# Moving the layer-end and output normalisation from VectorE to ScalarE, with a GPSIMD-made shift

A Trainium2 kernel in raw Bass, reviewed for correctness before it was run.

## The reference

~~~python
import numpy as np
import jax
import jax.numpy as jnp
def _softmax(x, axis=-1):
    return jax.nn.softmax(x, axis=axis)
def _gelu(x):
    return jax.nn.gelu(x, approximate=True)
def _silu(x):
    return jax.nn.silu(x)
def _sigmoid(x):
    return jax.nn.sigmoid(x)
def _layernorm(x, axis=-1, eps=1e-05):
    m = jnp.mean(x, axis=axis, keepdims=True)
    v = jnp.var(x, axis=axis, keepdims=True)
    return (x - m) / jnp.sqrt(v + eps)
def _scatter_add(tgt, idx, src, axis=0):
    return tgt.at[idx].add(src)
def _segment_sum(src, seg, n):
    return jax.ops.segment_sum(src, seg, n)
kernel_name = 'mk_gnn_resnorm_d4_gnn_r8_c6932c'
def setup_inputs(seed: int=0):
    np.random.seed(seed)
    _w = jnp.asarray
    def _rec_inputs():
        import jax
        import jax.numpy as jnp
        _gk = jax.random.key(seed)
        x = -0.000202 + 1 * jax.random.normal(jax.random.fold_in(_gk, 1), (6250, 128), jnp.float32)
        _s = jax.random.randint(jax.random.fold_in(_gk, 2), (50000,), 0, 6250, jnp.int32)
        _d = jax.random.randint(jax.random.fold_in(_gk, 3), (50000,), 0, 6250, jnp.int32)
        _loop = jnp.arange(6250, dtype=jnp.int32)
        src = jnp.concatenate([_s, _d, _loop])
        dst = jnp.concatenate([_d, _s, _loop])
        _o = jnp.argsort(dst, stable=True)
        src = src[_o]
        dst = dst[_o]
        edge_attr_128 = -8.513e-05 + 0.999844 * jax.random.normal(jax.random.fold_in(_gk, 12), (106250, 128), jnp.float32)
        edge_weight = jax.random.uniform(jax.random.fold_in(_gk, 14), (106250,), jnp.float32, 0.0, 0.999999)
        return (x, src, dst, edge_attr_128, edge_weight)
    x, src, dst, edge_attr_128, edge_weight = _rec_inputs()
    def _L0_gnn_setup():
        import jax, jax.numpy as jnp
        import numpy as np
        N_NODES = 6250
        N_EDGES = 100000
        D_IN = 128
        D_OUT = 128
        key = jax.random.key(seed)
        ks = jax.random.split(key, 6)
        x = jax.random.normal(ks[0], (N_NODES, D_IN), dtype=jnp.float32)
        edge_src = jax.random.randint(ks[1], (N_EDGES,), 0, N_NODES)
        edge_dst = jax.random.randint(ks[2], (N_EDGES,), 0, N_NODES)
        edge_val = jax.random.uniform(ks[3], (N_EDGES,), dtype=jnp.float32)
        W = jax.random.normal(ks[4], (D_OUT, D_IN), dtype=jnp.float32) / np.sqrt(D_IN)
        b = jax.random.normal(ks[5], (D_OUT,), dtype=jnp.float32) * 0.01
        return {'x': x, 'edge_src': edge_src, 'edge_dst': edge_dst, 'edge_val': edge_val, 'W': W, 'b': b}
    _L0_gnn_all = _L0_gnn_setup()
    _L0_gnn_in = {k: v for k, v in _L0_gnn_all.items() if k in ('W', 'b')}
    del _L0_gnn_all
    def _L1_gnn_setup():
        import jax, jax.numpy as jnp
        import numpy as np
        N = 12500
        E = 200000
        D_IN = 128
        D_HID = 128
        def gcn_conv(x, src, dst, norm, W, b, n_nodes):
            h = x @ W
            msg = h[src] * norm[:, None]
            out = jax.ops.segment_sum(msg, dst, num_segments=n_nodes)
            return out + b
        def _prep_edges(edge_index, n_nodes):
            loops = jnp.arange(n_nodes, dtype=edge_index.dtype)
            src = jnp.concatenate([edge_index[0], loops])
            dst = jnp.concatenate([edge_index[1], loops])
            deg = jax.ops.segment_sum(jnp.ones_like(dst, dtype=jnp.float32), dst, num_segments=n_nodes)
            dinv = jnp.where(deg > 0, jax.lax.rsqrt(deg), 0.0)
            norm = dinv[src] * dinv[dst]
            return (src, dst, norm)
        key = jax.random.key(seed)
        k1, k2, k3, k4 = jax.random.split(key, 4)
        x = jax.random.normal(k1, (N, D_IN), dtype=jnp.float32)
        edge_index = jax.random.randint(k2, (2, E), 0, N, dtype=jnp.int64)
        s1 = 1.0 / np.sqrt(D_IN)
        s2 = 1.0 / np.sqrt(D_HID)
        W1 = jax.random.uniform(k3, (D_IN, D_HID), jnp.float32, -s1, s1)
        W2 = jax.random.uniform(k4, (D_HID, D_HID), jnp.float32, -s2, s2)
        b1 = jnp.zeros((D_HID,), jnp.float32)
        b2 = jnp.zeros((D_HID,), jnp.float32)
        return {'x': x, 'edge_index': edge_index, 'W1': W1, 'b1': b1, 'W2': W2, 'b2': b2}
    _L1_gnn_all = _L1_gnn_setup()
    _L1_gnn_in = {k: v for k, v in _L1_gnn_all.items() if k in ('W1', 'b1', 'W2', 'b2')}
    del _L1_gnn_all
    def _L2_gnn_setup():
        import jax, jax.numpy as jnp
        import numpy as np
        N_NODES = 2500
        N_EDGES = 80000
        D = 128
        EPS = 1e-05
        def _layernorm(x, g, b):
            mu = jnp.mean(x, axis=-1, keepdims=True)
            var = jnp.var(x, axis=-1, keepdims=True)
            return (x - mu) * jax.lax.rsqrt(var + EPS) * g + b
        key = jax.random.key(seed)
        ks = jax.random.split(key, 16)
        s = lambda fan_in: 1.0 / np.sqrt(fan_in)
        inp = {'h_V': jax.random.normal(ks[0], (N_NODES, D), jnp.float32), 'h_E': jax.random.normal(ks[1], (N_EDGES, D), jnp.float32), 'edge_idx': jax.random.randint(ks[2], (2, N_EDGES), 0, N_NODES, jnp.int64), 'W1': jax.random.uniform(ks[3], (3 * D, D), jnp.float32, -s(3 * D), s(3 * D)), 'b1': jnp.zeros((D,), jnp.float32), 'W2': jax.random.uniform(ks[4], (D, D), jnp.float32, -s(D), s(D)), 'b2': jnp.zeros((D,), jnp.float32), 'W3': jax.random.uniform(ks[5], (D, D), jnp.float32, -s(D), s(D)), 'b3': jnp.zeros((D,), jnp.float32), 'Wd1': jax.random.uniform(ks[6], (D, 4 * D), jnp.float32, -s(D), s(D)), 'bd1': jnp.zeros((4 * D,), jnp.float32), 'Wd2': jax.random.uniform(ks[7], (4 * D, D), jnp.float32, -s(4 * D), s(4 * D)), 'bd2': jnp.zeros((D,), jnp.float32), 'g1': jnp.ones((D,), jnp.float32), 'beta1': jnp.zeros((D,), jnp.float32), 'g2': jnp.ones((D,), jnp.float32), 'beta2': jnp.zeros((D,), jnp.float32)}
        return inp
    _L2_gnn_all = _L2_gnn_setup()
    _L2_gnn_in = {k: v for k, v in _L2_gnn_all.items() if k in ('W1', 'b1', 'W2', 'b2', 'W3', 'b3', 'Wd1', 'bd1', 'Wd2', 'bd2', 'g1', 'beta1', 'g2', 'beta2')}
    del _L2_gnn_all
    def _L3_gnn_setup():
        import jax, jax.numpy as jnp
        import numpy as np
        N = 6250
        D = 128
        E = 100000
        key = jax.random.key(seed)
        k1, k2, k3, k4 = jax.random.split(key, 4)
        x = jax.random.normal(k1, (N, D), dtype=jnp.float32)
        W = jax.random.normal(k2, (2 * D, D), dtype=jnp.float32) * (1.0 / np.sqrt(D))
        edge_src = jax.random.randint(k3, (E,), 0, N, dtype=jnp.int32)
        edge_dst = jax.random.randint(k4, (E,), 0, N, dtype=jnp.int32)
        edge_val = jnp.ones((E,), dtype=jnp.float32)
        return {'x': x, 'W': W, 'edge_src': edge_src, 'edge_dst': edge_dst, 'edge_val': edge_val}
    _L3_gnn_all = _L3_gnn_setup()
    _L3_gnn_in = {k: v for k, v in _L3_gnn_all.items() if k in ('W',)}
    del _L3_gnn_all
    return {'x': x, 'src': src, 'dst': dst, 'edge_attr_128': edge_attr_128, 'edge_weight': edge_weight, 'L0_gnn_W': _L0_gnn_in['W'], 'L0_gnn_b': _L0_gnn_in['b'], 'L1_gnn_W1': _L1_gnn_in['W1'], 'L1_gnn_b1': _L1_gnn_in['b1'], 'L1_gnn_W2': _L1_gnn_in['W2'], 'L1_gnn_b2': _L1_gnn_in['b2'], 'L2_gnn_W1': _L2_gnn_in['W1'], 'L2_gnn_b1': _L2_gnn_in['b1'], 'L2_gnn_W2': _L2_gnn_in['W2'], 'L2_gnn_b2': _L2_gnn_in['b2'], 'L2_gnn_W3': _L2_gnn_in['W3'], 'L2_gnn_b3': _L2_gnn_in['b3'], 'L2_gnn_Wd1': _L2_gnn_in['Wd1'], 'L2_gnn_bd1': _L2_gnn_in['bd1'], 'L2_gnn_Wd2': _L2_gnn_in['Wd2'], 'L2_gnn_bd2': _L2_gnn_in['bd2'], 'L2_gnn_g1': _L2_gnn_in['g1'], 'L2_gnn_beta1': _L2_gnn_in['beta1'], 'L2_gnn_g2': _L2_gnn_in['g2'], 'L2_gnn_beta2': _L2_gnn_in['beta2'], 'L3_gnn_W': _L3_gnn_in['W']}
def reference(x, src, dst, edge_attr_128, edge_weight, L0_gnn_W, L0_gnn_b, L1_gnn_W1, L1_gnn_b1, L1_gnn_W2, L1_gnn_b2, L2_gnn_W1, L2_gnn_b1, L2_gnn_W2, L2_gnn_b2, L2_gnn_W3, L2_gnn_b3, L2_gnn_Wd1, L2_gnn_bd1, L2_gnn_Wd2, L2_gnn_bd2, L2_gnn_g1, L2_gnn_beta1, L2_gnn_g2, L2_gnn_beta2, L3_gnn_W):
    import jax
    import jax.numpy as jnp
    def _L0_gnn_ref(x, edge_src, edge_dst, edge_val, W, b):
        import jax, jax.numpy as jnp
        import numpy as np
        N_NODES = 6250
        N_EDGES = 100000
        D_IN = 128
        D_OUT = 128
        msgs = edge_val[:, None] * x[edge_src]
        h = jax.ops.segment_sum(msgs, edge_dst, num_segments=N_NODES)
        out = jnp.einsum('nd,od->no', h, W) + b
        return jax.nn.relu(out)
    def _L1_gnn_ref(x, edge_index, W1, b1, W2, b2):
        import jax, jax.numpy as jnp
        import numpy as np
        N = 12500
        E = 200000
        D_IN = 128
        D_HID = 128
        def gcn_conv(x, src, dst, norm, W, b, n_nodes):
            h = x @ W
            msg = h[src] * norm[:, None]
            out = jax.ops.segment_sum(msg, dst, num_segments=n_nodes)
            return out + b
        def _prep_edges(edge_index, n_nodes):
            loops = jnp.arange(n_nodes, dtype=edge_index.dtype)
            src = jnp.concatenate([edge_index[0], loops])
            dst = jnp.concatenate([edge_index[1], loops])
            deg = jax.ops.segment_sum(jnp.ones_like(dst, dtype=jnp.float32), dst, num_segments=n_nodes)
            dinv = jnp.where(deg > 0, jax.lax.rsqrt(deg), 0.0)
            norm = dinv[src] * dinv[dst]
            return (src, dst, norm)
        n_nodes = x.shape[0]
        src, dst, norm = _prep_edges(edge_index, n_nodes)
        h = gcn_conv(x, src, dst, norm, W1, b1, n_nodes)
        h = jax.nn.relu(h)
        out = gcn_conv(h, src, dst, norm, W2, b2, n_nodes)
        return out
    def _L2_gnn_ref(h_V, h_E, edge_idx, W1, b1, W2, b2, W3, b3, Wd1, bd1, Wd2, bd2, g1, beta1, g2, beta2):
        import jax, jax.numpy as jnp
        import numpy as np
        N_NODES = 2500
        N_EDGES = 80000
        D = 128
        EPS = 1e-05
        def _layernorm(x, g, b):
            mu = jnp.mean(x, axis=-1, keepdims=True)
            var = jnp.var(x, axis=-1, keepdims=True)
            return (x - mu) * jax.lax.rsqrt(var + EPS) * g + b
        src_idx, tgt_idx = (edge_idx[0], edge_idx[1])
        n = h_V.shape[0]
        h_EV = jnp.concatenate([h_E, h_V[src_idx], h_V[tgt_idx]], axis=-1)
        h = jax.nn.relu(h_EV @ W1 + b1)
        h = jax.nn.relu(h @ W2 + b2)
        h_message = h @ W3 + b3
        msg_sum = jax.ops.segment_sum(h_message, tgt_idx, num_segments=n)
        cnt = jax.ops.segment_sum(jnp.ones((h_message.shape[0],), h_message.dtype), tgt_idx, num_segments=n)
        dh = msg_sum / cnt[:, None]
        h_V = _layernorm(h_V + dh, g1, beta1)
        dh = jax.nn.relu(h_V @ Wd1 + bd1) @ Wd2 + bd2
        h_V = _layernorm(h_V + dh, g2, beta2)
        return h_V
    def _L3_gnn_ref(x, W, edge_src, edge_dst, edge_val):
        import jax, jax.numpy as jnp
        import numpy as np
        N = 6250
        D = 128
        E = 100000
        n = x.shape[0]
        msgs = edge_val[:, None] * x[edge_dst]
        h1 = jax.ops.segment_sum(msgs, edge_src, num_segments=n)
        degree = jax.ops.segment_sum(edge_val, edge_src, num_segments=n)
        h1 = h1 / (degree[:, None] + 1e-06)
        h = jnp.concatenate([x, h1], axis=1)
        return h @ W
    edge_index = jnp.stack([src, dst])
    x = _layernorm(x + _L0_gnn_ref(x, src, dst, edge_weight, L0_gnn_W, L0_gnn_b), axis=-1)
    x = _layernorm(x + _L1_gnn_ref(x, edge_index, L1_gnn_W1, L1_gnn_b1, L1_gnn_W2, L1_gnn_b2), axis=-1)
    x = _layernorm(x + _L2_gnn_ref(x, edge_attr_128, edge_index, L2_gnn_W1, L2_gnn_b1, L2_gnn_W2, L2_gnn_b2, L2_gnn_W3, L2_gnn_b3, L2_gnn_Wd1, L2_gnn_bd1, L2_gnn_Wd2, L2_gnn_bd2, L2_gnn_g1, L2_gnn_beta1, L2_gnn_g2, L2_gnn_beta2), axis=-1)
    x = _layernorm(x + _L3_gnn_ref(x, L3_gnn_W, src, dst, edge_weight), axis=-1)
    return x
_drawn_inputs = setup_inputs
def setup_inputs(seed=0):
    import zlib
    import numpy as np
    out = dict(_drawn_inputs(seed))
    spreads = {'L1_gnn_b1': (0.0, 0.1),
     'L1_gnn_b2': (0.0, 0.1),
     'L2_gnn_b1': (0.0, 0.8),
     'L2_gnn_b2': (0.0, 0.487),
     'L2_gnn_b3': (0.0, 0.1),
     'L2_gnn_bd1': (0.0, 0.387),
     'L2_gnn_bd2': (0.0, 0.1),
     'L2_gnn_g1': (1.0, 0.2),
     'L2_gnn_beta1': (0.0, 0.1),
     'L2_gnn_g2': (1.0, 0.2),
     'L2_gnn_beta2': (0.0, 0.1)}
    factors = {'edge_attr_128': 8.0, 'L0_gnn_b': 8.0, 'L2_gnn_W1': 2.884}
    for name, (base, spread) in spreads.items():
        noise = np.random.default_rng([zlib.crc32(name.encode()), seed]).standard_normal(out[name].shape)
        drawn = base * np.exp(spread * noise) if base else spread * noise
        out[name] = jnp.asarray(drawn.astype(out[name].dtype))
    for name, factor in factors.items():
        out[name] = (out[name] * factor).astype(out[name].dtype)
    return out
~~~

## The kernel before

This version passed the check below.

Parts that the change does not touch are left out, as marked.

~~~python
import concourse.bass as bass
from concourse import mybir
from contextlib import ExitStack
P = 128
N_NODES = 6250
N_EDGES = 106250
BLOCKS = -(-N_NODES // P)
NODES = BLOCKS * P
GROUP = 7
GROUPS = BLOCKS // GROUP
SPAN = GROUP * P
HALF = 8
BATCH = 4
ITERATIONS = -(-N_EDGES // (P * HALF * 2))
CHUNKS = ITERATIONS * HALF * 2
EDGES = CHUNKS * P
CHUNKS_AHEAD = CHUNKS + 2 * HALF
STEPS = CHUNKS // BATCH
WIDE = NODES + P
ROW = P + 1
EPS = 1e-5
TABLES = BATCH
ZERO_PARTS = 10
ZERO_COLS = WIDE * ROW // P // ZERO_PARTS
def gnn_program(nc, x, edge_attr_t, first_dst, dst_t, src_t, weight_t, w0_t, w1, w2, e_w1, e_w2, e_w3,
                e_wd1, e_wd2, w_last, row_vectors, e_b1, e_b2, e_bd1, out):
    f32, bf16, i32, u32 = mybir.dt.float32, mybir.dt.bfloat16, mybir.dt.int32, mybir.dt.uint32
    ALU = mybir.AluOpType
    ACT = mybir.ActivationFunctionType
    AX = mybir.AxisListType
    ds = bass.ds
    with ExitStack() as ctx:
        def sb(name, shape, dt=f32):
            return ctx.enter_context(nc.sbuf_tensor(name, shape, dt))
        def sem(name):
            return ctx.enter_context(nc.semaphore(name))
        def dram(name, shape, dt=f32):
            return nc.dram_tensor(name, shape, dt, kind="Internal").ap()
# ... lines 39 to 46 left out
        X = sb("X", [P, BLOCKS, P])
# ... lines 48 to 63 left out
        WL = sb("WL", [P, 2, P])
# ... lines 65 to 84 left out
        def in_space(at, *shape):
            n = shape[0] * shape[1]
            return space[:, at:at + n].rearrange("p (a b) -> p a b", b=shape[1])
        G, Gw, O, Win = ([in_space((2 * n + b) * HALF * P, HALF, P) for b in range(2)] for n in range(4))
        turned_rows = [space[:, (6 * HALF * P + n * SPAN // 2):(6 * HALF * P + (n + 1) * SPAN // 2)].bitcast(bf16)
                       .rearrange("p (a b) -> p a b", b=P) for n in range(3)]
        PQ = in_space(0, GROUP, 2 * P)
        HD = in_space(0, 4, SPAN)
        SG = in_space(0, TABLES, GROUP * ROW)
        S1 = acc[:, 0:GROUP * ROW]
        IX = [sb(f"IX{b}", [P, HALF], i32) for b in range(2)]
        rows3 = [sb(f"rows3{b}", [3, HALF * P], bf16) for b in range(2)]
        OT = [sb(f"OT{b}", [P, BATCH, P]) for b in range(2)]
        ET = [sb(f"ET{b}", [P, BATCH, P]) for b in range(2)]
# ... lines 99 to 103 left out
        R = [sb(f"R{b}", [P, BATCH, ROW]) for b in range(2)]
        RX = [sb(f"RX{b}", [P, BATCH], i32) for b in range(2)]
        stage = sb("stage", [P, SPAN])
        firstF = stage[0:1, 0:CHUNKS]
        A = sb("A", [P, GROUP, P])
        V = sb("V", [P, GROUP, P])
        T = sb("T", [P, GROUP, P])
        TX = sb("TX", [P, GROUP, P])
        XT = sb("XT", [P, SPAN])
        HT = V[:].rearrange("p a b -> p (a b)")
        repeats = HT[:, 0:CHUNKS]
        low_bits, high_bits = XT[:, 0:CHUNKS], HT[:, 0:CHUNKS]
        dstF = TX[:].rearrange("p a b -> p (a b)")[:, 0:CHUNKS]
        stats = [sb(f"stats{n}", [P, GROUP, 6]) for n in range(2)]
        mv = [sb(f"mv{n}", [P, GROUP, 2]) for n in range(2)]
        var = [sb(f"var{n}", [P, GROUP]) for n in range(2)]
        rstd = [sb(f"rstd{n}", [P, GROUP]) for n in range(2)]
        rstd_dinv = sb("rstd_dinv", [P, GROUP])
        degree = sb("degree", [P, GROUP])
        per_degree = sb("per_degree", [P, GROUP])
        minus_half = sb("minus_half", [P, BLOCKS])
        B = sb("B", [P, GROUP, P])
        ps = ctx.enter_context(nc.psum_tensor("ps", [P, 8, 512], f32))
        N_LOADS = 17 + 10
        loaded = sem("loaded")
        made_iota = sem("made_iota")
        dve_step = sem("dve_step")
        setup_bc = sem("setup_bc")
        setup_dloc = sem("setup_dloc")
        setup_tr = sem("setup_tr")
        setup_ev = sem("setup_ev")
        rows_out = sem("rows_out")
        zeroed = sem("zeroed")
        gate = {n: sem(f"gate_{n}") for n in ("pool", "act", "dve", "sp")}
        idx_ready = [[sem(f"idx_ready{k}{b}") for b in range(2)] for k in range(4)]
        gathered = [[sem(f"gathered{k}{b}") for b in range(2)] for k in range(4)]
# ... lines 140 to 146 left out
        row_index = sem("row_index")
        acc_clear = sem("acc_clear")
        counted = sem("counted")
        count_out = sem("count_out")
        count_in = sem("count_in")
        deg_made = sem("deg_made")
        root_made = sem("root_made")
        acc_staged = [sem(f"acc_staged{s}") for s in range(4)]
        product = [sem(f"product{s}") for s in range(5)]
        product_read = [sem(f"product_read{s}") for s in range(5)]
        var_ready = [sem(f"var_ready{s}") for s in range(6)]
        root_ready = [sem(f"root_ready{s}") for s in range(6)]
        x_kept = {s: sem(f"x_kept{s}") for s in (2, 3)}
        t_ready = [sem(f"t_ready{s}") for s in range(5)]
        t_stored = [sem(f"t_stored{s}") for s in range(5)]
        turned = [sem(f"turned{s}") for s in range(5)]
        acc_set = [sem(f"acc_set{s}") for s in range(5)]
        pq_product = sem("pq_product")
        pq_ready = sem("pq_ready")
        pq_stored = sem("pq_stored")
        pad_stored = sem("pad_stored")
        e_loaded = [sem(f"e_loaded{b}") for b in range(2)]
        q_loaded = [sem(f"q_loaded{b}") for b in range(2)]
        e_positions = sem("e_positions")
        ot_made = sem("ot_made")
# ... lines 172 to 216 left out
        class Steps:
# ... lines 218 to 225 left out
            def wait(self, back):
                n = self.base + self.k - back
                self.eng.wait_ge(dve_step, n if self.i is None else self.i * self.per + n)
            def enter(self, i, per, start=0):
                self.base += self.k - start * per
# ... lines 231 to 237 left out
        def _(sp):
            SP = mybir.EngineType.SP
# ... lines 240 to 248 left out
            ]:
                sp.dma_start(tile, source).then_inc(loaded, 16)
            for v in range(10):
                sp.dma_start(vec[:, v, :], row_vectors[v:v + 1, :].broadcast_to([P, P])).then_inc(loaded, 16)
# ... lines 253 to 265 left out
            sp.wait_ge(count_out, 16)
            sp.dma_start(count[:], count_row_d.rearrange("(b p) -> p b", p=P), allow_slow_non_contiguous=True).then_inc(count_in, 16)
            def store_groups(s, table, ready):
                rows = table[0:NODES, :].rearrange("(b p) d -> p b d", p=P)
                with sp.Fori(0, GROUPS) as g:
                    sp.wait_ge(ready, g + 1)
                    sp.dma_start(rows[:, ds(g * GROUP, GROUP), :], T[:]).then_inc(t_stored[s], 16)
            store_groups(0, table1, t_ready[0])
            store_groups(1, table2, t_ready[1])
# ... lines 275 to 307 left out
            store_groups(3, table_x, t_ready[3])
            sp.wait_ge(t_stored[3], 16 * GROUPS)
            def load_last(i, b):
                c = i * 2 * HALF + b * HALF
# ... lines 312 to 335 left out
            sp.wait_ge(out_stored, 16 * GROUPS)
        @block.gpsimd
        def _(pool):
            nc.gpsimd.iota(iotaI, pattern=[[1, P]], base=0, channel_multiplier=0).then_inc(made_iota, 1)
            nc.gpsimd.iota(iopI[:], pattern=[[0, 1]], base=0, channel_multiplier=1).then_inc(made_iota, 1)
            nc.gpsimd.memset(zeros[:], 0.0).then_inc(made_iota, 1)
            nc.gpsimd.memset(acc[:], 0.0).then_inc(made_iota, 1)
            nc.gpsimd.memset(count_row[:], 0.0).then_inc(made_iota, 1)
            nc.gpsimd.memset(minus_half[:], -0.5).then_inc(made_iota, 1)
            nc.gpsimd.memset(srcI[:, CHUNKS:CHUNKS_AHEAD], 0).then_inc(made_iota, 1)
            pool.wait_ge(made_iota, 7)
            pool.wait_ge(loaded, 16 * N_LOADS)
            def gather_half(k, table, used, i, b):
                pool.wait_ge(idx_ready[k][b], i + 1)
                if used is not None:
                    pool.wait_ge(used[b], i)
                elif not (type(i) is int and i == 0):
                    pool.wait_ge(h1_product, i * 4 + (2 * b - 2))
                pool.sem_inc(gate["pool"], 1)
                for j in range(HALF):
                    pool.indirect_dma_start(
                        G[b][:, j, :], None, table,
                        bass.IndirectOffsetOnAxis(ap=IX[b][:, j:j + 1].bitcast(u32), axis=0),
                    ).then_inc(gathered[k][b], 16)
            def gathers(k, table, used):
                for b in range(2):
                    gather_half(k, table, used, 0, b)
                with pool.Fori(1, ITERATIONS) as i:
                    for b in range(2):
                        gather_half(k, table, used, i, b)
            def rsqrt(s, n, z):
                pool.wait_ge(var_ready[s], n + 1)
                nc.gpsimd.tensor_tensor(rstd[z][:], var[z][:], minus_half[:, 0:GROUP], ALU.pow).then_inc(root_ready[s], 1)
            def rsqrts(s, first):
                with pool.Fori(first, GROUPS) as g:
                    rsqrt(s, g, 0)
            gathers(0, x, scaled)
            rsqrt(0, 0, 0)
            pool.wait_ge(deg_made, 1)
            nc.gpsimd.tensor_tensor(dinv[:], dinv[:], minus_half[:], ALU.pow).then_inc(root_made, 1)
            rsqrts(0, 1)
            pool.wait_ge(t_stored[0], 16 * GROUPS)
            gathers(1, table1, summed[1])
            pool.wait_ge(t_stored[1], 16 * GROUPS)
            gathers(2, table2, summed[2])
            rsqrts(2, 0)
            pool.wait_ge(acc_staged[2], GROUPS)
            nc.gpsimd.memset(acc[:], 0.0).then_inc(acc_clear, 1)
            pool.wait_ge(pq_stored, 32 * GROUPS)
            gathers(3, table_p, None)
            rsqrt(3, 0, 0)
            def mlp_part(g):
                rsqrt(3, g + 1, 0)
                rsqrt(4, g * 2, 1)
                rsqrt(4, g * 2 + 1, 1)
            with pool.Fori(0, GROUPS - 1) as g:
                mlp_part(g)
            rsqrt(4, 2 * GROUPS - 2, 1)
            rsqrt(4, 2 * GROUPS - 1, 1)
            pool.wait_ge(zeroed, 16 * TABLES * ZERO_PARTS)
            with pool.Fori(0, ITERATIONS * 2) as i:
                for q in range(2):
                    t = i * 2 + q
                    pool.wait_ge(r_ready, t + 1)
                    for j in range(BATCH):
                        pool.wait_ge(scattered[j], t * 16)
                        pool.sem_inc(gate["pool"], 1)
                        pool.indirect_dma_start(
                            sums_d[j],
                            bass.IndirectOffsetOnAxis(ap=RX[q][:, j:j + 1].bitcast(u32), axis=0),
                            R[q][:, j, :], None, compute_op=ALU.add,
                        ).then_inc(scattered[j], 16)
                    pool.sem_inc(r_free, 1)
            rsqrts(5, 0)
        @block.scalar
        def _(act):
            act.wait_ge(made_iota, 7)
            act.wait_ge(loaded, 16 * N_LOADS)
            def indices(k, b, i):
                nc.scalar.copy(IX[b][:], srcI[:, ds(i * 2 * HALF + b * HALF, HALF)]).then_inc(idx_ready[k][b], 1)
            def indices_ahead(k):
                for b in range(2):
                    indices(k, b, 0)
                with act.Fori(0, ITERATIONS) as i:
                    for b in range(2):
                        act.wait_ge(gathered[k][b], i * (16 * HALF) + 16 * HALF)
                        act.sem_inc(gate["act"], 1)
                        indices(k, b, i + 1)
            for b in range(2):
                indices(0, b, 0)
            with act.Fori(0, ITERATIONS) as i:
                for b in range(2):
                    act.wait_ge(gathered[0][b], i * (16 * HALF) + 16 * HALF)
                    act.sem_inc(gate["act"], 1)
                    indices(0, b, i + 1)
                    act.wait_ge(summed[0][b], i)
                    act.sem_inc(gate["act"], 1)
                    for j in range(HALF):
                        last = nc.scalar.activation(Gw[b][:, j, :], G[b][:, j, :], ACT.Copy,
                                                    scale=wt[:, ds(i * 2 * HALF + b * HALF + j, 1)])
                    last.then_inc(scaled[b], 1)
            def set_acc(s, g):
                act.wait_ge(turned[s], g + 1)
                act.sem_inc(gate["act"], 1)
                nc.scalar.copy(acc_group(g), bank(2, 2)[:, 0:SPAN]).then_inc(acc_set[s], 1)
            def stage_group(s, g):
                act.wait_ge(product[s], g)
                act.sem_inc(gate["act"], 1)
                nc.scalar.copy(stage[:], acc_group(g)).then_inc(acc_staged[s], 1)
            def keep_x(s, g):
                act.wait_ge(t_ready[s], g + 1)
                act.sem_inc(gate["act"], 1)
                nc.scalar.copy(x_group(g), T[:]).then_inc(x_kept[s], 1)
            def all_added(k):
                for b in range(2):
                    act.wait_ge(added[k][b], ITERATIONS)
            all_added(0)
            stage_group(0, 0)
            stage_group(0, 1)
            set_acc(0, 0)
            with act.Fori(1, GROUPS - 1) as g:
                stage_group(0, g + 1)
# ... lines 458 to 481 left out
            with act.Fori(0, GROUPS - 1) as g:
                stage_group(2, g + 1)
                keep_x(2, g)
                project(g)
            keep_x(2, GROUPS - 1)
            project(GROUPS - 1)
            def relu_h1(t, par):
                act.wait_ge(h1_product, t + 1)
                if not (type(t) is int and t < 2):
                    act.wait_ge(h2_product, t - 1)
                nc.scalar.activation(H1[par][:].rearrange("p a b -> p (a b)"), bank(2 + par), ACT.Relu,
                                     bias=eb1[:, 0:1]).then_inc(h1_ready, 1)
            def edge_iteration(i):
                for s in range(4):
                    t = i * 4 + s
                    relu_h1(t, s % 2)
                    if s % 2 == 0:
                        act.wait_ge(gathered[3][s // 2], i * (16 * HALF) + 16 * HALF)
                        act.sem_inc(gate["act"], 1)
                        indices(3, s // 2, i + 1)
            for b in range(2):
# ... lines 503 to 506 left out
            def hidden(g):
# ... lines 508 to 510 left out
                for h in range(4):
                    for z in range(2):
                        act.wait_ge(hid_product, g * 8 + (2 * h + z + 1))
                        nc.scalar.activation(HD[:, h, z * (SPAN // 2):(z + 1) * (SPAN // 2)],
                                             bank(4 + z)[:, 0:SPAN // 2], ACT.Relu,
                                             bias=ebd1[:, h:h + 1]).then_inc(hid_ready, 1)
            act.wait_ge(e_added, STEPS)
            stage_group(3, 0)
            stage_group(3, 1)
            hidden(0)
            stage_group(3, 2)
            with act.Fori(1, GROUPS - 2) as g:
                hidden(g)
                keep_x(3, g - 1)
                stage_group(3, g + 2)
            hidden(GROUPS - 2)
            keep_x(3, GROUPS - 3)
            hidden(GROUPS - 1)
            keep_x(3, GROUPS - 2)
            keep_x(3, GROUPS - 1)
            act.wait_ge(row_index, 1)
            def weigh(i, q, b, t, par):
                act.wait_ge(m_product, t + 1)
                if not (type(t) is int and t < 2):
                    act.wait_ge(r_product, t - 1)
                act.sem_inc(gate["act"], 1)
                c = i * 2 * HALF + (b * HALF + q * BATCH)
                for j in range(BATCH):
                    nc.scalar.activation(Mw[par][:, j, 0:P], bank(2 + par)[:, j * P:(j + 1) * P], ACT.Copy,
                                         scale=wt[:, ds(c + j, 1)])
                nc.scalar.copy(Mw[par][:, :, P:ROW], wt[:, ds(c, BATCH)].unsqueeze(2)).then_inc(m_ready, 1)
            def evacuate_r(i, q, b, t, par):
                act.wait_ge(r_product, t + 1)
                if not (type(t) is int and t < 1):
                    act.wait_ge(r_free, t)
                act.sem_inc(gate["act"], 1)
                nc.scalar.copy(RX[par][:], rowI[:, ds(i * 2 * HALF + (b * HALF + q * BATCH), BATCH)])
                nc.scalar.copy(R[par][:], bank(4, 2).rearrange("p (a b) -> p a b", b=256)[:, :, 0:ROW]
                               ).then_inc(r_ready, 1)
            def last_iteration(i, start):
                for s in range(4):
                    t = i * 4 + s
                    weigh(i, s % 2, s // 2, t, s % 2)
                    if s == 0:
                        if not start:
                            evacuate_r(i - 1, 1, 1, t - 1, 1)
                    else:
                        evacuate_r(i, (s - 1) % 2, (s - 1) // 2, t - 1, (s - 1) % 2)
            last_iteration(0, True)
            with act.Fori(1, ITERATIONS) as i:
                last_iteration(i, False)
            evacuate_r(ITERATIONS - 1, 1, 1, STEPS - 1, 1)
            def evacuate_last(g):
                act.wait_ge(turned[4], g + 1)
                act.wait_ge(product[4], g)
                nc.scalar.copy(XT[:], bank(2, 2)[:, 0:SPAN])
                nc.scalar.copy(HT[:], bank(4, 2)[:, 0:SPAN]).then_inc(acc_set[4], 1)
            def finish(g):
                act.wait_ge(t_ready[4], g + 1)
                act.dma_start(out.rearrange("(b p) d -> p b d", p=P)[:, ds(g * GROUP, GROUP), :], A[:]
                              ).then_inc(out_stored, 16)
            evacuate_last(0)
            with act.Fori(0, GROUPS - 1) as g:
                evacuate_last(g + 1)
                finish(g)
            finish(GROUPS - 1)
        @block.vector
        def _(dve):
            DVE = mybir.EngineType.DVE
            step = Steps(dve)
            VB0, VB1, VB2, VB3, VBD2, VG1, VBE1, VG2, VBE2, VB2E = range(10)
# ... lines 582 to 585 left out
            step(nc.vector.tensor_copy(iop[:], iopI[:]))
            nc.vector.tensor_scalar(pick_dst[:], iop[0:3, 0:1].broadcast_to([3, P]), 0.0, None,
                                    ALU.is_equal)
            nc.vector.tensor_scalar(pick_src[:], iop[0:3, 0:1].broadcast_to([3, P]), 0.0, None,
                                    ALU.is_gt)
            nc.vector.tensor_scalar(trash[:], iop[:], float(NODES), None, ALU.add)
            nc.vector.tensor_scalar(ident[:], iota[:], iop[:, 0:1], None, ALU.is_equal)
            nc.vector.tensor_scalar(lower[:], iota[:], iop[:, 0:1], None, ALU.is_lt)
            dve.wait_ge(loaded, 16 * N_LOADS)
            nc.vector.tensor_copy(srcF[:], srcI[:, 0:CHUNKS])
            step(nc.vector.tensor_scalar(low_bits.bitcast(i32), srcI[:, 0:CHUNKS], P - 1, None, ALU.bitwise_and))
            step(nc.vector.tensor_copy(high_bits, low_bits.bitcast(i32)))
            step(nc.vector.tensor_copy(low_bits, high_bits))
            step(nc.vector.tensor_tensor(high_bits, srcF[:], low_bits, ALU.subtract))
            nc.vector.tensor_scalar(minus_b2[:], vec[:, VB2E, :], -1.0, None, ALU.mult)
            step(nc.vector.tensor_copy(T[:, 0, :], eb2[:, 0:1].broadcast_to([P, P])))
            nc.vector.tensor_copy(dloc[:, 0:CHUNKS], dstI[:])
# ... lines 603 to 623 left out
            def sums(k):
# ... lines 625 to 627 left out
                with dve.Fori(0, ITERATIONS) as i:
                    step.enter(i, per)
                    for b in range(2):
# ... lines 631 to 640 left out
                        for j in range(HALF):
                            if k == 2 and j < 6:
                                q = j // 3
                                if j % 3 == 0:
# ... lines 645 to 648 left out
                                elif j % 3 == 1:
                                    step.go(nc.vector.tensor_tensor(eq[:], eq[:], over(lower[:], BATCH), ALU.mult))
                                else:
                                    step.go(nc.vector.tensor_reduce(repeats[:, ds(c + q * BATCH, BATCH)], eq[:],
                                                                    axis=AX.X, op=ALU.add))
                                step.wait(1)
                            add(j)
                            if k == 0:
                                step.wait(1)
                                add_count(j)
                            step.wait(1 if k == 0 or (k == 2 and j < 5) else 0)
                            if k == 2 and j in (0, 3):
                                dve.sem_inc(eq_made[j // 3], 1)
                        if k == 0:
                            step.wait(0)
                        dve.sem_inc(added[k][b], 1)
                        make_onehot(k, i + 1, b)
                    step.leave(ITERATIONS)
            def statistics(s, source, z=0):
                for j in range(GROUP):
                    last = nc.vector.bn_stats(stats[z][:, j, :], source[:, j, :])
                step(last)
                dve.sem_inc(gate["dve"], 1)
                for j in range(GROUP):
                    last = nc.vector.bn_aggr(mv[z][:, j, :], stats[z][:, j, :])
                step(last)
                nc.vector.tensor_scalar(var[z][:], mv[z][:, :, 1], EPS, None, ALU.add).then_inc(var_ready[s], 1)
            def root_of(s, g):
                dve.wait_ge(root_ready[s], g + 1)
                dve.sem_inc(gate["dve"], 1)
            def normalise(to, source, z=0, scale=None):
                scale = rstd[z] if scale is None else scale
                for j in range(GROUP):
                    last = nc.vector.tensor_scalar(to[:, j, :], source[:, j, :], mv[z][:, j, 0:1], scale[:, j:j + 1],
                                                   ALU.subtract, ALU.mult)
                return last
            def scaled_by(to, source, by, g, row):
                for j in range(GROUP):
                    last = nc.vector.scalar_tensor_tensor(to[:, j, :], source[:, j, :],
                                                          by[:, ds(g * GROUP + j, 1)], vec[:, row, :],
                                                          ALU.mult, ALU.add)
                return last
            D = blocks_of(bank(0, 2))
            dve.wait_ge(made_iota, 5)
            sums(0)
            dve.sem_inc(counted, 1)
            def wait_t_free(s, g):
                dve.wait_ge(t_stored[s], g * 16)
                dve.wait_ge(turned[s], g)
            def group0(g, start):
                dve.wait_ge(t_ready[0], g)
                dve.wait_ge(product[0], g + 1)
                nc.vector.scalar_tensor_tensor(A[:], D, 0.0, x_group(g), ALU.max, ALU.add
                                               ).then_inc(product_read[0], 1)
                dve.wait_ge(product_read[0], g + 1)
                statistics(0, A[:])
                root_of(0, g)
                normalise(x_group(g), A[:])
                if start:
                    dve.wait_ge(count_in, 16)
                    nc.vector.tensor_scalar(dinv[:], count[:], 1.0, None, ALU.add).then_inc(deg_made, 1)
                    nc.vector.reciprocal(cinv[:], count[:])
                    dve.wait_ge(root_made, 1)
                step(nc.vector.tensor_tensor(rstd_dinv[:], rstd[0][:], dinv[:, ds(g * GROUP, GROUP)], ALU.mult))
                wait_t_free(0, g)
                dve.sem_inc(gate["dve"], 1)
                normalise(T[:], A[:], 0, rstd_dinv).then_inc(t_ready[0], 1)
            group0(0, True)
            with dve.Fori(1, GROUPS) as g:
                step.enter(g, 3, 1)
# ... lines 719 to 722 left out
            with dve.Fori(0, GROUPS) as g:
                dve.wait_ge(t_ready[1], g)
                dve.wait_ge(product[1], g + 1)
                scaled_by(A[:], D, dinv, g, VB1).then_inc(product_read[1], 1)
                dve.wait_ge(product_read[1], g + 1)
                wait_t_free(1, g)
                nc.vector.scalar_tensor_tensor(T[:], A[:], 0.0, along(dinv[:, ds(g * GROUP, GROUP)]),
                                               ALU.max, ALU.mult).then_inc(t_ready[1], 1)
            dve.wait_ge(acc_set[1], GROUPS)
            sums(2)
# ... lines 733 to 736 left out
            with dve.Fori(0, GROUPS) as g:
                step.enter(g, 3)
                dve.wait_ge(t_ready[2], g)
                dve.wait_ge(product[2], g + 1)
                scaled_by(A[:], D, dinv, g, VB2).then_inc(product_read[2], 1)
# ... lines 742 to 745 left out
                dve.wait_ge(turned[2], g)
                dve.wait_ge(x_kept[2], g)
                dve.sem_inc(gate["dve"], 1)
                normalise(T[:], A[:]).then_inc(t_ready[2], 1)
                step.leave(GROUPS)
            dve.wait_ge(acc_clear, 1)
# ... lines 752 to 779 left out
            def edge_iteration(i, start, end):
                for s in range(4):
# ... lines 782 to 786 left out
                    else:
                        adds = iter(())
                    next(adds, None)
                    if not (end and s == 3):
                        spread(t + 1, (s + 1) % 2)
                    next(adds, None)
                    if s % 2 == 0:
                        edge_onehot(i, s // 2, t)
                        next(adds, None)
                    if not (start and s == 0):
                        max_h2(t - 1, (s + 1) % 2)
                    for _ in adds:
                        pass
            spread(0, 0)
            edge_iteration(0, True, False)
            with dve.Fori(1, ITERATIONS - 1) as i:
                step.enter(i, 4 * BATCH, 1)
                edge_iteration(i, False, False)
                step.leave(ITERATIONS - 1)
            edge_iteration(ITERATIONS - 1, False, True)
            max_h2(STEPS - 1, 1)
            for s in (1, 2, 3):
                for _ in edge_adds(ITERATIONS - 1, s, STEPS - 4 + s):
                    pass
            MLP = blocks_of(bank(6, 2))
            def before_mlp(g):
# ... lines 813 to 815 left out
                step(nc.vector.tensor_tensor(A[:], A[:], x_group(g), ALU.add))
                statistics(3, A[:])
            def mlp_input(g):
                dve.wait_ge(root_ready[3], g + 1)
                dve.sem_inc(gate["dve"], 1)
                step(normalise(A[:], A[:]))
                step(nc.vector.tensor_tensor(A[:], A[:], over(vec[:, VG1, :], GROUP), ALU.mult))
                dve.wait_ge(turned[3], g)
                nc.vector.tensor_tensor(V[:], A[:], over(vec[:, VBE1, :], GROUP), ALU.add).then_inc(v_ready, 1)
                dve.wait_ge(v_ready, g + 1)
            def behind_mlp(g):
                dve.wait_ge(ffn_product, g + 1)
                statistics(4, MLP, 1)
            def layer_end(g):
                dve.wait_ge(root_ready[4], g * 2 + 1)
                dve.sem_inc(gate["dve"], 1)
                normalise(B[:], MLP, 1).then_inc(ffn_read, 1)
                dve.wait_ge(ffn_read, g + 1)
                step(nc.vector.tensor_tensor(B[:], B[:], over(vec[:, VG2, :], GROUP), ALU.mult))
                step(nc.vector.tensor_tensor(B[:], B[:], over(vec[:, VBE2, :], GROUP), ALU.add))
                step(nc.vector.tensor_tensor(B[:], B[:], x_group(g), ALU.add))
                statistics(4, B[:], 1)
                dve.wait_ge(root_ready[4], g * 2 + 2)
                dve.wait_ge(t_stored[3], g * 16)
                dve.wait_ge(x_kept[3], g)
                dve.sem_inc(gate["dve"], 1)
                normalise(T[:], B[:], 1).then_inc(t_ready[3], 1)
                dve.wait_ge(t_ready[3], g + 1)
            before_mlp(0)
            mlp_input(0)
            with dve.Fori(0, GROUPS - 1) as g:
                step.enter(g, 3 + 2 + 2 + 5)
                before_mlp(g + 1)
                mlp_input(g + 1)
                behind_mlp(g)
                layer_end(g)
                step.leave(GROUPS - 1)
            behind_mlp(GROUPS - 1)
            layer_end(GROUPS - 1)
            def last_spread(i, s, t, par):
                dve.wait_ge(l_bc, t + 1)
                if not (type(t) is int and t < 2):
                    dve.wait_ge(m_product, t - 1)
                nc.vector.tensor_scalar(OT[par][:].rearrange("p a b -> p (a b)"), bank(6 * par), iop[:, 0:1], None,
                                        ALU.is_equal).then_inc(l_ot, 1)
                if not (type(t) is int and t < 2):
                    dve.wait_ge(r_product, t - 1)
                nc.vector.tensor_tensor(ET[par][:], blocks_of(bank(6 * par + 1), P, BATCH),
# ... lines 864 to 870 left out
            def mean_rows(g):
# ... lines 872 to 875 left out
                S1v = S1.rearrange("p (a b) -> p a b", b=ROW)
                step(nc.vector.tensor_scalar(degree[:], S1v[:, :, P], 1e-6, None, ALU.add))
                step(nc.vector.reciprocal(per_degree[:], degree[:]))
                dve.wait_ge(turned[4], g)
                dve.sem_inc(gate["dve"], 1)
                nc.vector.tensor_copy(T[:], x_group(g))
                nc.vector.tensor_tensor(TX[:], S1v[:, :, 0:P], along(per_degree[:]), ALU.mult).then_inc(tx_ready, 1)
                dve.wait_ge(tx_ready, g + 1)
            def result(g):
                dve.wait_ge(product[4], g + 1)
                dve.wait_ge(out_stored, g * 16)
                nc.vector.tensor_tensor(A[:], D, x_group(g), ALU.add).then_inc(product_read[4], 1)
                dve.wait_ge(product_read[4], g + 1)
                statistics(5, A[:])
                root_of(5, g)
                normalise(A[:], A[:]).then_inc(t_ready[4], 1)
            mean_rows(0)
            with dve.Fori(0, GROUPS - 1) as g:
                step.enter(g, 2 + 2)
                mean_rows(g + 1)
                result(g)
                step.leave(GROUPS - 1)
            result(GROUPS - 1)
        @block.tensor
        def _(pe):
            mm = nc.tensor.matmul
            pe.wait_ge(setup_dloc, 1)
            half_c = CHUNKS // 2
            for z in range(2):
                last = mm(bank(z)[:, 0:half_c], ones[0:1, :], firstF[0:1, z * half_c:(z + 1) * half_c],
                          start=True, stop=True)
            last.then_inc(setup_bc, 1)
            pe.wait_ge(setup_dloc, 2)
            mm(bank(1)[:, 0:P], T[:, 0, :], EW3[:], start=True, stop=True)
            for a in range(-(-CHUNKS // P)):
                n = min(P, CHUNKS - a * P)
                for source, at in ((dloc[:], 2), (low_bits, 4), (high_bits, 6)):
                    last = nc.tensor.transpose(bank(at, 2)[0:n, a * P:(a + 1) * P], source[:, a * P:a * P + n],
                                               ident[:])
            last.then_inc(setup_tr, 1)
            pe.wait_ge(setup_ev, 6)
            def sums(k):
                with pe.Fori(0, ITERATIONS) as i:
                    for b in range(2):
                        if k == 2:
                            pe.wait_ge(srow_in[b], i * 16 + 16)
                            for q in range(2):
                                pe.wait_ge(eq_made[q], i * 2 + b)
                                mm(bank(4 + q), pick_src[:], rows3[b][:, q * 512:(q + 1) * 512],
                                   start=True, stop=True).then_inc(src_bc, 1)
                        rows = Gw[b] if k == 0 else G[b]
                        pe.wait_ge(onehot[k][b], i + 1)
                        pe.wait_ge(added[k][b], i)
                        if k == 0:
                            for j in range(HALF):
                                mm(bank(4 + 2 * b, 2)[0:1, j * P:(j + 1) * P], ones[:, 0:1], O[b][:, j, :],
                                   start=True, stop=True)
                            pe.wait_ge(scaled[b], i + 1)
                        else:
# ... lines 935 to 958 left out
            def tail_t(s):
                def tail(g):
                    pe.wait_ge(t_ready[s], g + 1)
                    pe.wait_ge(acc_set[s], g)
                    turn(s, T, None, g).then_inc(turned[s], 1)
                return tail
            def tail_pq(g):
# ... lines 966 to 1036 left out
            def tail_mlp(g):
                pe.wait_ge(v_ready, g + 1)
                turn(3, V, None, g).then_inc(turned[3], 1)
                pe.wait_ge(acc_set[3], g + 1)
                for h in range(4):
# ... lines 1042 to 1116 left out
def kernel(**inputs):
# ... lines 1118 to 1145 left out
    for name, value in arrays.items():
        feeds[f"in_{name}"] = np.ascontiguousarray(value)
        args.append(nc.dram_tensor(f"in_{name}", value.shape, mybir.dt.from_np(value.dtype),
                                   kind="ExternalInput").ap())
    args.append(nc.dram_tensor("out_x", (NODES, P), mybir.dt.float32, kind="ExternalOutput").ap())
# ... lines 1151 to 1154 left out
~~~

## The change

The last normalise of the third layer and the normalise of the output leave VectorE, the busy engine of both phases, and run on ScalarE as `ACT.Identity` with per-partition scale and bias. VectorE now only computes statistics and a negated mean. GPSIMD raises the variance to the power -0.5 as before, then multiplies by `minus_mean` to give `shift`. ScalarE writes T (or A in place), raises `t_ready`, and goes on to copy T into X or to store the output.

~~~diff
--- before.py
+++ after.py
@@ -117,8 +117,10 @@
         stats = [sb(f"stats{n}", [P, GROUP, 6]) for n in range(2)]
         mv = [sb(f"mv{n}", [P, GROUP, 2]) for n in range(2)]
         var = [sb(f"var{n}", [P, GROUP]) for n in range(2)]
         rstd = [sb(f"rstd{n}", [P, GROUP]) for n in range(2)]
+        minus_mean = sb("minus_mean", [P, GROUP])
+        shift = sb("shift", [P, GROUP])
         rstd_dinv = sb("rstd_dinv", [P, GROUP])
         degree = sb("degree", [P, GROUP])
         per_degree = sb("per_degree", [P, GROUP])
         minus_half = sb("minus_half", [P, BLOCKS])
@@ -155,8 +157,9 @@
         product = [sem(f"product{s}") for s in range(5)]
         product_read = [sem(f"product_read{s}") for s in range(5)]
         var_ready = [sem(f"var_ready{s}") for s in range(6)]
         root_ready = [sem(f"root_ready{s}") for s in range(6)]
+        shift_ready = {s: sem(f"shift_ready{s}") for s in (4, 5)}
         x_kept = {s: sem(f"x_kept{s}") for s in (2, 3)}
         t_ready = [sem(f"t_ready{s}") for s in range(5)]
         t_stored = [sem(f"t_stored{s}") for s in range(5)]
         turned = [sem(f"turned{s}") for s in range(5)]
@@ -368,8 +371,11 @@
                 nc.gpsimd.tensor_tensor(rstd[z][:], var[z][:], minus_half[:, 0:GROUP], ALU.pow).then_inc(root_ready[s], 1)
             def rsqrts(s, first):
                 with pool.Fori(first, GROUPS) as g:
                     rsqrt(s, g, 0)
+            def shifts(s, n, g, z):
+                pool.wait_ge(root_ready[s], n + 1)
+                nc.gpsimd.tensor_tensor(shift[:], minus_mean[:], rstd[z][:], ALU.mult).then_inc(shift_ready[s], 1)
             gathers(0, x, scaled)
             rsqrt(0, 0, 0)
             pool.wait_ge(deg_made, 1)
             nc.gpsimd.tensor_tensor(dinv[:], dinv[:], minus_half[:], ALU.pow).then_inc(root_made, 1)
@@ -387,12 +393,14 @@
             def mlp_part(g):
                 rsqrt(3, g + 1, 0)
                 rsqrt(4, g * 2, 1)
                 rsqrt(4, g * 2 + 1, 1)
+                shifts(4, g * 2 + 1, g, 1)
             with pool.Fori(0, GROUPS - 1) as g:
                 mlp_part(g)
             rsqrt(4, 2 * GROUPS - 2, 1)
             rsqrt(4, 2 * GROUPS - 1, 1)
+            shifts(4, 2 * GROUPS - 1, GROUPS - 1, 1)
             pool.wait_ge(zeroed, 16 * TABLES * ZERO_PARTS)
             with pool.Fori(0, ITERATIONS * 2) as i:
                 for q in range(2):
                     t = i * 2 + q
@@ -405,9 +413,11 @@
                             bass.IndirectOffsetOnAxis(ap=RX[q][:, j:j + 1].bitcast(u32), axis=0),
                             R[q][:, j, :], None, compute_op=ALU.add,
                         ).then_inc(scattered[j], 16)
                     pool.sem_inc(r_free, 1)
-            rsqrts(5, 0)
+            with pool.Fori(0, GROUPS) as g:
+                rsqrt(5, g, 0)
+                shifts(5, g, g, 0)
         @block.scalar
         def _(act):
             act.wait_ge(made_iota, 7)
             act.wait_ge(loaded, 16 * N_LOADS)
@@ -441,8 +451,19 @@
             def stage_group(s, g):
                 act.wait_ge(product[s], g)
                 act.sem_inc(gate["act"], 1)
                 nc.scalar.copy(stage[:], acc_group(g)).then_inc(acc_staged[s], 1)
+            def normalise(to, source, s, g, z):
+                act.wait_ge(shift_ready[s], g + 1)
+                for j in range(GROUP):
+                    last = nc.scalar.activation(to[:, j, :], source[:, j, :], ACT.Identity,
+                                                bias=shift[:, j:j + 1], scale=rstd[z][:, j:j + 1])
+                return last
+            def end_of_layer(g):
+                if not (type(g) is int and g < 1):
+                    act.wait_ge(t_stored[3], g * 16)
+                normalise(T, B, 4, g, 1).then_inc(t_ready[3], 1)
+                keep_x(3, g)
             def keep_x(s, g):
                 act.wait_ge(t_ready[s], g + 1)
                 act.sem_inc(gate["act"], 1)
                 nc.scalar.copy(x_group(g), T[:]).then_inc(x_kept[s], 1)
@@ -520,15 +541,15 @@
             hidden(0)
             stage_group(3, 2)
             with act.Fori(1, GROUPS - 2) as g:
                 hidden(g)
-                keep_x(3, g - 1)
+                end_of_layer(g - 1)
                 stage_group(3, g + 2)
             hidden(GROUPS - 2)
-            keep_x(3, GROUPS - 3)
+            end_of_layer(GROUPS - 3)
             hidden(GROUPS - 1)
-            keep_x(3, GROUPS - 2)
-            keep_x(3, GROUPS - 1)
+            end_of_layer(GROUPS - 2)
+            end_of_layer(GROUPS - 1)
             act.wait_ge(row_index, 1)
             def weigh(i, q, b, t, par):
                 act.wait_ge(m_product, t + 1)
                 if not (type(t) is int and t < 2):
@@ -565,8 +586,9 @@
                 act.wait_ge(product[4], g)
                 nc.scalar.copy(XT[:], bank(2, 2)[:, 0:SPAN])
                 nc.scalar.copy(HT[:], bank(4, 2)[:, 0:SPAN]).then_inc(acc_set[4], 1)
             def finish(g):
+                normalise(A, A, 5, g, 0).then_inc(t_ready[4], 1)
                 act.wait_ge(t_ready[4], g + 1)
                 act.dma_start(out.rearrange("(b p) d -> p b d", p=P)[:, ds(g * GROUP, GROUP), :], A[:]
                               ).then_inc(out_stored, 16)
             evacuate_last(0)
@@ -663,16 +685,18 @@
                             step.wait(0)
                         dve.sem_inc(added[k][b], 1)
                         make_onehot(k, i + 1, b)
                     step.leave(ITERATIONS)
-            def statistics(s, source, z=0):
+            def statistics(s, source, z=0, minus=False):
                 for j in range(GROUP):
                     last = nc.vector.bn_stats(stats[z][:, j, :], source[:, j, :])
                 step(last)
                 dve.sem_inc(gate["dve"], 1)
                 for j in range(GROUP):
                     last = nc.vector.bn_aggr(mv[z][:, j, :], stats[z][:, j, :])
                 step(last)
+                if minus:
+                    nc.vector.tensor_scalar(minus_mean[:], mv[z][:, :, 0], -1.0, None, ALU.mult)
                 nc.vector.tensor_scalar(var[z][:], mv[z][:, :, 1], EPS, None, ALU.add).then_inc(var_ready[s], 1)
             def root_of(s, g):
                 dve.wait_ge(root_ready[s], g + 1)
                 dve.sem_inc(gate["dve"], 1)
@@ -824,8 +848,10 @@
                 nc.vector.tensor_tensor(V[:], A[:], over(vec[:, VBE1, :], GROUP), ALU.add).then_inc(v_ready, 1)
                 dve.wait_ge(v_ready, g + 1)
             def behind_mlp(g):
                 dve.wait_ge(ffn_product, g + 1)
+                if not (type(g) is int and g < 1):
+                    dve.wait_ge(t_ready[3], g)
                 statistics(4, MLP, 1)
             def layer_end(g):
                 dve.wait_ge(root_ready[4], g * 2 + 1)
                 dve.sem_inc(gate["dve"], 1)
@@ -833,15 +859,9 @@
                 dve.wait_ge(ffn_read, g + 1)
                 step(nc.vector.tensor_tensor(B[:], B[:], over(vec[:, VG2, :], GROUP), ALU.mult))
                 step(nc.vector.tensor_tensor(B[:], B[:], over(vec[:, VBE2, :], GROUP), ALU.add))
                 step(nc.vector.tensor_tensor(B[:], B[:], x_group(g), ALU.add))
-                statistics(4, B[:], 1)
-                dve.wait_ge(root_ready[4], g * 2 + 2)
-                dve.wait_ge(t_stored[3], g * 16)
-                dve.wait_ge(x_kept[3], g)
-                dve.sem_inc(gate["dve"], 1)
-                normalise(T[:], B[:], 1).then_inc(t_ready[3], 1)
-                dve.wait_ge(t_ready[3], g + 1)
+                statistics(4, B[:], 1, True)
             before_mlp(0)
             mlp_input(0)
             with dve.Fori(0, GROUPS - 1) as g:
                 step.enter(g, 3 + 2 + 2 + 5)
@@ -885,11 +905,9 @@
                 dve.wait_ge(product[4], g + 1)
                 dve.wait_ge(out_stored, g * 16)
                 nc.vector.tensor_tensor(A[:], D, x_group(g), ALU.add).then_inc(product_read[4], 1)
                 dve.wait_ge(product_read[4], g + 1)
-                statistics(5, A[:])
-                root_of(5, g)
-                normalise(A[:], A[:]).then_inc(t_ready[4], 1)
+                statistics(5, A[:], 0, True)
             mean_rows(0)
             with dve.Fori(0, GROUPS - 1) as g:
                 step.enter(g, 2 + 2)
                 mean_rows(g + 1)
~~~

## The check

The check is the build for the chip, then a run in the instruction-level simulator with its race detector on. The run must end, and the outputs must be finite and agree with the reference within bounds. The ways it can end:

A. it passes
B. a data race: two accesses to the same memory (SBUF, PSUM or DRAM) that nothing orders, a PSUM bank conflict among them
C. a semaphore race: a wait that different increments can meet, or an increment or clear that is not ordered with a wait and can change what the wait sees
D. deadlock or hang: instructions wait on each other for ever, whether the build finds the cycle, the simulator stops, or the run times out
E. NaN or inf turns up in an output or on the way
F. wrong values: finite, but they differ from the reference by more than the check allows
G. a read of memory that was never written or still holds another tile's data, or an access out of bounds
H. the build refuses the kernel: no space, an operand or instruction that the hardware rules do not allow, or a check of the builder such as low-precision accumulation
I. the chip stops the program with an error

## The review, before the run

**Counts.** GROUPS is 7. `statistics` still makes two steps, so `step.enter(g, 3 + 2 + 2 + 5)` and `2 + 2` still match. `root_ready[4]` gets two increments a group, and `shifts(4, g * 2 + 1, g, 1)` waits for 2g+2, which is exact. `shift_ready[4]` and `[5]` reach 7. `t_ready[3]` and `t_ready[4]` now have only ScalarE as producer, one increment a group.

**B, rstd[1], var[1], minus_mean, shift in the MLP phase.** ScalarE reads B, `rstd[1]` and `shift` for group g, then raises `t_ready[3]`. VectorE's `behind_mlp(g+1)` waits for that with `dve.wait_ge(t_ready[3], g)`. Only then can it write `var[1]`, let GPSIMD rewrite `rstd[1]`, rewrite B in `layer_end`, and refresh `minus_mean`. Safe, including the call with GROUPS-1.

**minus_mean to GPSIMD.** It is written just before the `var` instruction that carries `var_ready`. Completion in engine order is already relied on, as with RX before R in `evacuate_r`. Safe.

**Output phase.** `result(g+1)` waits for `out_stored` at 16(g+1), which follows ScalarE's in-place normalise and its DMA. A, `var[0]`, `rstd[0]`, `minus_mean` and `shift` are all covered. `act.wait_ge(t_ready[4], g + 1)` orders the DMA behind the activations.

**X.** `keep_x(3, g)` writes `x_group(g)` after VectorE read it in `layer_end(g)`, through `var_ready` and `shift_ready`. Safe.

**Deadlock.** `behind_mlp(1)` needs `end_of_layer(0)`, which ScalarE reaches after `hidden(1)`. That needs V of group 1, made before `behind_mlp(0)`, and no later FFN result. The old `x_kept[3]` wait made almost the same cycle-free demand. In the tail, `behind_mlp(6)` needs `end_of_layer(5)`, after `hidden(6)`; fine.

**Build and numerics.** Static operands with register waits and a pointer bias already occur in `relu_h1`. The Trainium skill, "ScalarE: Activation LUTs", allows both scale and bias as [128,1] pointers. Two [P,7] tiles and two semaphores cost little. x·rstd − mean·rstd in fp32 is close enough to (x − mean)·rstd here. The new normalise has no `gate` increment, unlike VectorE's, but `hidden` and `relu_h1` have none either.

**T, the least trusted place.** Old VectorE code waited for both readers of T before rewriting it: `t_stored[3]` and `x_kept[3]`. The new `end_of_layer` keeps only `t_stored[3]`; nothing waits on `x_kept[3]` any more. The other reader, the copy in `keep_x(3, g)`, now shares ScalarE with the writer.

In the loop a chain closes this. Between `end_of_layer(g)` and the next lies a whole `hidden`, whose later `hid_product` waits should depend on earlier `hid_ready` increments from ScalarE. Those increments come after the copy.

In the tail, `end_of_layer(GROUPS - 2)` is followed at once by `end_of_layer(GROUPS - 1)`. The writer for group 6 waits for `t_stored[3]` ≥ 96 and `shift_ready[4]` ≥ 7. The first descends from `t_ready[3]` = 6, raised before the copy. The second descends from `behind_mlp(6)`, which also rests on `t_ready[3]` = 6 and on `hidden(6)`, both before the copy. So no semaphore orders the read of T in `keep_x(3, 5)` before the write of T for group 6; only ScalarE's program order does.

The rest of the kernel never leaves such a pair to program order. `dve.wait_ge(t_ready[1], g)` before rewriting A, `dve.wait_ge(v_ready, g + 1)` and `dve.wait_ge(tx_ready, g + 1)` appear to be same-engine write-after-read guards. That suggests the detector demands them. If it accepts in-order reads on one engine, the version passes, since the values are right either way.

Chances: A 42, B 45, C 2, D 3, E 1, F 2, G 1, H 3, I 1.

Forecast: B.

## The result

The version failed with a data race.

~~~text
RaceCondition: Single-core race (core 0)
WRITE(T) without proper synchronization with prior op READ(T) which is Activation instruction #1678, but this WRITE is only synchronized with Activation instructions through #1677.
Prior Instruction I-2035 : ACT TensorCopy out=[dt.float32@X_set+4480:[[6272, 128], [1, 896]]] in=[dt.float32@T_set:[[896, 128], [1, 896]]]  update:S[x_kept3]++1
Current Instruction I-2038 : ACT Activation wait:S[shift_ready4]>=7 out=[dt.float32@T_set:[[896, 128], [1, 128]]] in=[dt.float32@B_set:[[896, 128], [1, 128]], dt.float32@shift_set:[[7, 128], [1, 1]], dt.float32@rstd1_set:[[7, 128], [1, 1]], 0] func=ActivationFunctionType.Identity 
~~~

## The repair

A later version passed the same check. Against the failing version:

~~~diff
--- before.py
+++ after.py
@@ -455,18 +455,19 @@
             def normalise(to, source, s, g, z):
                 act.wait_ge(shift_ready[s], g + 1)
                 for j in range(GROUP):
                     last = nc.scalar.activation(to[:, j, :], source[:, j, :], ACT.Identity,
                                                 bias=shift[:, j:j + 1], scale=rstd[z][:, j:j + 1])
                 return last
             def end_of_layer(g):
                 if not (type(g) is int and g < 1):
                     act.wait_ge(t_stored[3], g * 16)
+                    act.wait_ge(x_kept[3], g)
                 normalise(T, B, 4, g, 1).then_inc(t_ready[3], 1)
                 keep_x(3, g)
             def keep_x(s, g):
                 act.wait_ge(t_ready[s], g + 1)
                 act.sem_inc(gate["act"], 1)
                 nc.scalar.copy(x_group(g), T[:]).then_inc(x_kept[s], 1)
             def all_added(k):
                 for b in range(2):
                     act.wait_ge(added[k][b], ITERATIONS)
~~~

## Why

The tile is T. In the third layer's tail ScalarE now both reads T and writes it. `keep_x(3, g)` reads it with `nc.scalar.copy(x_group(g), T[:]).then_inc(x_kept[s], 1)`, and the next group's `normalise(T, B, 4, g, 1)` writes it.

Before the change, VectorE wrote T, and `layer_end` first waited for both readers: `dve.wait_ge(t_stored[3], g * 16)` for the store DMA and `dve.wait_ge(x_kept[3], g)` for the copy. The change carried only the first wait into `end_of_layer`. After that, no printed line waits on `x_kept[3]`.

The message names the pair. The read writes `X_set+4480`. A group is SPAN = 7 · 128 = 896 columns, so 4480 / 896 = 5: it is the copy of group 5. The write waits for `shift_ready4` ≥ 7, which is g + 1 for g = 6. These are `end_of_layer(GROUPS - 2)` and `end_of_layer(GROUPS - 1)`, which stand next to each other in the code.

ScalarE's order there is:

1. the seven activations of group 5, the last raising `t_ready[3]` to 6;
2. the copy of T into X, raising `x_kept[3]` to 6;
3. the wait for `t_stored[3]` ≥ 96 and for `shift_ready[4]` ≥ 7;
4. the first activation of group 6, writing `T[:, 0, :]`.

Both waits in step 3 lead back to step 1. The store DMA starts on `t_ready[3]` = 6. The shift comes from `behind_mlp(6)`, which waits for `t_ready[3]` ≥ 6. Neither leads back to step 2. That agrees with the tool's numbers: the write is synchronised with ScalarE only through #1677, and the read is #1678. ScalarE's program order alone did not count as order between this read and the later write for this detector.

Every earlier pair of groups has a `hidden` between the two `end_of_layer` calls. Its `hid_product` waits probably depend on `hid_ready` increments that follow the copy, which would order those pairs. The report fell on the only pair with no `hidden` between, which fits. Parts of `hidden` and `tail_mlp` are left out, so the chain cannot be followed line by line.

The repair adds `act.wait_ge(x_kept[3], g)` in front of the normalise. For g = 6 it asks for six increments. Groups 0 to 5 each raise the semaphore once, so the sixth is the completion of group 5's copy. This is a real wait for the read to complete, so it cures the fault instead of hiding it. It cannot deadlock: all the copies it counts stand earlier in the same queue.

The wait is under `if not (type(g) is int and g < 1)`, but `end_of_layer` is never called with a Python 0. Group 0 comes from the loop, where the wait is for 0 and is met at once. The repair changes nothing else, so `shift`, `minus_mean`, `B`, the other removed VectorE waits and the output path had no part in this failure.

## On a chip

Harm on the chip is unlikely, though no chip run is shown. By the code, group 6's write waits for a VectorE chain that starts only at `t_ready[3]` = 6 and includes three 896-element `tensor_tensor` instructions, over 1 µs each by the fp32 formula of the Trainium skill's "VectorE: DVE Perf Modes", while the copy of 896 elements takes about 0.9 µs on ScalarE by "ScalarE: Activation LUTs". That is a margin of time and not a guarantee; no page measures a write after a read on ScalarE.

## The review in hindsight

The review was right and named the exact pair. The deciding step was the list of T's readers: it noted that the old code waited on `t_stored[3]` and `x_kept[3]`, that only the first was kept, and that "nothing waits on `x_kept[3]` any more". It then separated the loop from the tail, and showed that `t_stored[3]` ≥ 96 and `shift_ready[4]` ≥ 7 both descend from `t_ready[3]` = 6, raised before the copy.

What it left open was whether the detector accepts in-order accesses on one engine, hence A 42 against B 45. The printed code gave good grounds to lean further towards B: `dve.wait_ge(t_ready[1], g)` before VectorE rewrites A guards exactly such a write after a read on one engine, and the review cited that line itself.

## What to carry to other kernels

When work moves from one engine to another, list every wait that stood in front of the old writer and carry over each one that the new writer's other waits do not already imply, even where the reader now shares an engine with the writer. This race detector did not accept program order on one engine as ordering a write after a read. Check the calls peeled off after a loop separately: here the reported pair was the one where two calls stand back to back, with no other work between them to supply a semaphore chain.
